# A change to a kernel

A Trainium2 kernel in Tile for eight cores. Each change is traced through the code before it is run; then its result is given, and at the end why.

## The inputs

From the reference program:

~~~python
kernel_name = 'mk_prb_d1_jaxref_r4_b561d4'
_drawn_inputs = setup_float32
def setup_float32(seed: int=0):
    np.random.seed(seed)
    _w = jnp.asarray
    def _L0_attn_setup():
        import jax, jax.numpy as jnp
        import numpy as np
        D_MODEL = 512
        NUM_HEADS = 16
        DK = D_MODEL // NUM_HEADS
        key = jax.random.key(0)
        kx, kq, kk, kv, ko = jax.random.split(key, 5)
        s = 1.0 / np.sqrt(D_MODEL)
        return {'x': jax.random.normal(kx, (4, 512, D_MODEL), dtype=jnp.float32), 'Wq': jax.random.normal(kq, (D_MODEL, D_MODEL), dtype=jnp.float32) * s, 'Wk': jax.random.normal(kk, (D_MODEL, D_MODEL), dtype=jnp.float32) * s, 'Wv': jax.random.normal(kv, (D_MODEL, D_MODEL), dtype=jnp.float32) * s, 'Wo': jax.random.normal(ko, (D_MODEL, D_MODEL), dtype=jnp.float32) * s}
    _L0_attn_in = _L0_attn_setup()
    def _L0_ffn_setup():
        import jax, jax.numpy as jnp
        import numpy as np
        B, S, H, I = (1, 64, 512, 1536)
        def _quantized_matmul(x, w, scale):
            wq = w.astype(jnp.float8_e4m3fn).astype(x.dtype)
            y = jnp.einsum('bsi,io->bso', x, wq)
            return y * scale
        key = jax.random.key(0)
        ks = jax.random.split(key, 7)
        return {'x': jax.random.normal(ks[0], (B, S, H), dtype=jnp.float32), 'gate_w': jax.random.normal(ks[1], (H, I), dtype=jnp.float32) * 0.02, 'up_w': jax.random.normal(ks[2], (H, I), dtype=jnp.float32) * 0.02, 'down_w': jax.random.normal(ks[3], (I, H), dtype=jnp.float32) * 0.02, 'gate_scale': jax.random.uniform(ks[4], (I,), dtype=jnp.float32, minval=0.5, maxval=1.5), 'up_scale': jax.random.uniform(ks[5], (I,), dtype=jnp.float32, minval=0.5, maxval=1.5), 'down_scale': jax.random.uniform(ks[6], (H,), dtype=jnp.float32, minval=0.5, maxval=1.5)}
    _L0_ffn_in = _L0_ffn_setup()
    _d = {'L0_attn_x': _L0_attn_in['x'], 'L0_attn_Wq': _L0_attn_in['Wq'], 'L0_attn_Wk': _L0_attn_in['Wk'], 'L0_attn_Wv': _L0_attn_in['Wv'], 'L0_attn_Wo': _L0_attn_in['Wo'], 'L0_ffn_gate_w': _L0_ffn_in['gate_w'], 'L0_ffn_up_w': _L0_ffn_in['up_w'], 'L0_ffn_down_w': _L0_ffn_in['down_w'], 'L0_ffn_gate_scale': _L0_ffn_in['gate_scale'], 'L0_ffn_up_scale': _L0_ffn_in['up_scale'], 'L0_ffn_down_scale': _L0_ffn_in['down_scale']}
    _x0 = _d['L0_attn_x']
    _d['L0_attn_x'] = jax.random.normal(jax.random.fold_in(jax.random.key(0), 1), (4, 1024, 512), dtype=_x0.dtype)
    del _x0
    return _d
def setup_float32(seed=0):
    import zlib
    import numpy as np
    out = dict(_drawn_inputs(seed))
    spreads = {}
    factors = {}
    for name, (base, spread) in spreads.items():
        noise = np.random.default_rng([zlib.crc32(name.encode()), seed]).standard_normal(out[name].shape)
        drawn = base * np.exp(spread * noise) if base else spread * noise
        out[name] = jnp.asarray(drawn.astype(out[name].dtype))
    for name, factor in factors.items():
        out[name] = (out[name] * factor).astype(out[name].dtype)
    return out
def setup_inputs():
    return {k: jnp.asarray(v).astype(jnp.bfloat16) for k, v in setup_float32(0).items()}
~~~

## The kernel

This version passes the check below.

~~~python
import contextlib
from concourse import mybir
import concourse.bass as bass
from concourse.masks import make_identity
from concourse.libnrt import PhysicalAddress, get_dma_mask_from_physical, logical_to_physical_core_id
BF = mybir.dt.bfloat16
F32 = mybir.dt.float32
I16 = mybir.dt.int16
I32 = mybir.dt.int32
AX = mybir.AxisListType
ALU = mybir.AluOpType
ACT = mybir.ActivationFunctionType
GROUPS = [list(range(8))]
def input_shard_spec():
    return {
        "L0_attn_x": (("core_a", "core_b"), None, None),
        "L0_attn_Wq": ("hbm", None),
        "L0_attn_Wk": ("hbm", None),
        "L0_attn_Wv": ("hbm", None),
        "L0_ffn_gate_w": (("core_a", "core_b"), "hbm"),
        "L0_ffn_up_w": (("core_a", "core_b"), "hbm"),
        "L0_ffn_down_w": (("core_a", "core_b"), "hbm"),
        "L0_ffn_gate_scale": ("hbm",),
        "L0_ffn_up_scale": ("hbm",),
        "L0_ffn_down_scale": ("hbm",),
    }
ROUNDS = {
    0: [[(0, 0, 0, 512)], [(1, 128, 0, 384), (3, 384, 384, 128)], [(2, 256, 0, 256)]],
    1: [[(0, 0, 0, 512)], [(1, 0, 0, 512)], [(2, 0, 0, 512)], [(3, 0, 0, 512)], [(4, 0, 0, 512)],
        [(5, 128, 0, 384), (7, 384, 384, 128)], [(6, 256, 0, 256)]],
}
def phys_of(arm, r):
    return logical_to_physical_core_id(arm.logical - arm.logical % 8 + r, arm.node_id_4, trn_type="TRN2")
def route(arm, src, dst):
    return get_dma_mask_from_physical(phys_of(arm, src), phys_of(arm, dst))
def ones_in(mask):
    return bin(mask).count("1")
def kernel(tc, ins, outs):
    with tc.manual_schedule(engines=None):
        kernel_body(tc, ins, outs)
def kernel_body(tc, ins, outs):
    nc = tc.nc
    x = ins["L0_attn_x"]
    out = outs[0]
    with contextlib.ExitStack() as st:
        sb = st.enter_context(tc.tile_pool(name="sb", bufs=1))
        work = st.enter_context(tc.tile_pool(name="work", bufs=3))
        ppool = st.enter_context(tc.tile_pool(name="pp", bufs=10))
        ps = st.enter_context(tc.tile_pool(name="ps", bufs=4, space=bass.MemoryType.PSUM))
        pss = st.enter_context(tc.tile_pool(name="pss", bufs=1, space=bass.MemoryType.PSUM))
        early_st = contextlib.ExitStack()
        early = early_st.enter_context(tc.tile_pool(name="early", bufs=1))
        x_sb = sb.tile([128, 8, 512], BF, name="x_sb")
        wnat = {n: early.tile([128, 2, 512], BF, name=n + "n") for n in ("Wq", "Wk", "Wv")}
        def loadx(eng, t, n):
            eng.dma_start(out=x_sb[:, t:t + n, :],
                          in_=x[0, 128 * t:128 * (t + n), :].rearrange("(t p) d -> p t d", p=128))
        def loadw(eng, n):
            eng.dma_start(out=wnat[n][:], in_=ins["L0_attn_" + n][:, :].rearrange("(t p) d -> p t d", p=128))
        loadx(nc.sync, 0, 1)
        loadx(nc.scalar, 1, 1)
        loadx(nc.sync, 2, 1)
        loadx(nc.scalar, 3, 1)
        loadw(nc.sync, "Wq")
        loadw(nc.scalar, "Wk")
        gl = early.tile([128, 768], BF, name="gl")
        ul = early.tile([128, 768], BF, name="ul")
        dl = early.tile([128, 3, 256], BF, name="dl")
        gsb = early.tile([128, 768], BF, name="gsb")
        usb = early.tile([128, 768], BF, name="usb")
        dsb = early.tile([128, 256], BF, name="dsb")
        won = early.tile([128, 4, 2, 256], BF, name="won")
        wo_v = ins["L0_attn_Wo"][:, :].rearrange("(t p) d -> p t d", p=128)
        loadx(nc.sync, 4, 2)
        loadx(nc.scalar, 6, 2)
        nc.sync.dma_start(out=gl[:], in_=ins["L0_ffn_gate_w"][:, :])
        nc.sync.dma_start(out=gsb[:], in_=ins["L0_ffn_gate_scale"][:].partition_broadcast(128))
        nc.sync.dma_start(out=ul[:], in_=ins["L0_ffn_up_w"][:, :])
        loadw(nc.sync, "Wv")
        nc.sync.dma_start(out=usb[:], in_=ins["L0_ffn_up_scale"][:].partition_broadcast(128))
        nc.sync.dma_start(out=dl[:], in_=ins["L0_ffn_down_w"][:, :].rearrange("(a p) d -> p a d", p=128))
        nc.sync.dma_start(out=dsb[:], in_=ins["L0_ffn_down_scale"][:].partition_broadcast(128))
        ident = sb.tile([128, 128], BF, name="ident")
        make_identity(nc, ident[:])
        mhalf = sb.tile([128, 1], F32, name="mhalf")
        nc.gpsimd.memset(mhalf[:], -0.5)
        warm = sb.tile([128, 1], F32, name="warm")
        nc.scalar.activation(out=warm[:], in_=mhalf[:], func=ACT.Exp)
        V = sb.tile([128, 8, 8, 33], BF, name="V")
        nc.gpsimd.memset(V[:, :, :, 32:33], 1.0)
        pid = nc.partition_id()
        h = pid % 2
        nc.sync.dma_start(out=won[:, :, 0, :], in_=wo_v[:, :, bass.ds(h * 256, 256)])
        nc.sync.dma_start(out=won[:, :, 1, :], in_=wo_v[:, :, bass.ds((1 - h) * 256, 256)])
        gq = sb.tile([128, 768], BF, name="gq")
        uq = sb.tile([128, 768], BF, name="uq")
        dq = sb.tile([128, 3, 256], BF, name="dq")
        gw = sb.tile([128, 8, 768], BF, name="gw")
        uw = sb.tile([128, 8, 768], BF, name="uw")
        dw = sb.tile([128, 8, 768], BF, name="dw")
        snd = [sb.tile([128, 256], BF, name=f"snd{j}") for j in range(4)]
        rcv = [sb.tile([128, 256], BF, name=f"rcv{j}") for j in range(4)]
        osb = [sb.tile([128, 512], BF, name=f"osb{j}") for j in range(4)]
        og = [sb.tile([128, 7, 512], BF, name=f"og{j}") for j in range(4)]
        shared = [t[:] for t in (gw, uw, dw, *rcv, *og)]
        cc = st.enter_context(tc.collective(replica_groups=GROUPS, shared_outs=shared, sems=12))
        def bcast(dst, src, k):
            cc.remote_dma_broadcast_einops(dst, src, remote_sem=cc.sems[k], repeat="R p f -> S p R f")
            cc.wait_inc(cc.sems[k], 16, acquire=[dst])
        def send(arm, dst_ap, src_ap, k, dst):
            me = arm.logical % 8
            pa = PhysicalAddress.from_phys(phys_of(arm, dst))
            cc.remote_dma(dst_ap, src_ap, remote_sem=cc.sems[k], pid=pa.pnc, routing_id=pa.rid,
                          dma_engine_mask=route(arm, me, dst))
        def evac(dst, src, eng):
            if eng == "v":
                nc.vector.tensor_copy(dst, src)
            else:
                nc.scalar.copy(dst, src)
        wT = {n: sb.tile([128, 4, 256], BF, name=n + "T") for n in wnat}
        WoT = sb.tile([128, 4, 512], BF, name="WoT")
        def transpose4(dst, src, eng):
            p = ps.tile([128, 4, 128], BF, name="tp", tag="ps")
            for k in range(4):
                nc.tensor.transpose(p[:, k, :], src[:, 128 * k:128 * k + 128], ident[:])
            evac(dst, p[:], eng)
        def transpose_w(n, o, eng):
            transpose4(wT[n][:, :, 128 * o:128 * o + 128], wnat[n][:, o, :], eng)
        def transpose_wo(o, eng):
            transpose4(WoT[:, :, 128 * o:128 * o + 128], won[:, o].rearrange("p s c -> p (s c)"), eng)
        xnT = sb.tile([128, 4, 1024], BF, name="xnT")
        xown = sb.tile([128, 4, 4, 128], BF, name="xown")
        mvs, rss, xns = {}, {}, {}
        s6s, ves = {}, {}
        def ln_stats(t):
            s6s[t] = work.tile([128, 6], F32, name="s6")
            nc.vector.bn_stats(s6s[t][:], x_sb[:, t, :])
        def ln_aggr(t):
            mvs[t] = work.tile([128, 2], F32, name="mv", bufs=4)
            nc.vector.bn_aggr(mvs[t][:], s6s[t][:])
        def ln_rstd(t):
            ve = work.tile([128, 1], F32, name="ve")
            nc.vector.tensor_scalar(ve[:], mvs[t][:, 1:2], 1e-5, None, op0=ALU.add)
            rss[t] = work.tile([128, 1], F32, name="rs", bufs=4)
            nc.gpsimd.tensor_tensor(rss[t][:], ve[:], mhalf[:], op=ALU.pow)
        def ln_norm(t):
            xns[t] = early.tile([128, 512], BF, name="xn", bufs=6)
            nc.vector.tensor_scalar(xns[t][:], x_sb[:, t, :], mvs[t][:, 0:1], rss[t][:], op0=ALU.subtract, op1=ALU.mult)
        def ln_t(t, eng):
            transpose4(xnT[:, :, 128 * t:128 * t + 128], xns[t][:], eng)
        QTT = sb.tile([128, 2048], BF, name="QTT")
        KTT = sb.tile([128, 2048], BF, name="KTT")
        QT = [QTT[:, 0:1024], QTT[:, 1024:2048]]
        KT = [KTT[:, 0:1024], KTT[:, 1024:2048]]
        def qk(n, dst, g, lo, w, eng):
            p = ps.tile([128, 512], F32, name="mm", tag="ps")
            for k in range(4):
                nc.tensor.matmul(p[:, 0:w], lhsT=wT[n][:, k, 128 * g:128 * g + 128], rhs=xnT[:, k, lo:lo + w],
                                 start=(k == 0), stop=(k == 3))
            evac(dst[g][:, lo:lo + w], p[:, 0:w], eng)
        def vproj(t, eng):
            p = ps.tile([128, 256], F32, name="mmv", tag="ps")
            for k in range(4):
                nc.tensor.matmul(p[:], lhsT=xnT[:, k, 128 * t:128 * t + 128], rhs=wT["Wv"][:, k, :],
                                 start=(k == 0), stop=(k == 3))
            evac(V[:, t, :, 0:32], p[:].rearrange("p (h d) -> p h d", h=8), eng)
        MAGIC = float(1.5 * 2.0 ** 20)
        qtmp = {}
        def quant_a(src, nm):
            e = early.tile([128, 768], I16, name="qe")
            nc.vector.tensor_scalar(e[:], src.bitcast(I16), 0x7F80, None, op0=ALU.bitwise_and)
            qtmp[nm] = e2 = early.tile([128, 768], BF, name="qe2", bufs=2)
            nc.vector.tensor_scalar(e2[:], e[:].bitcast(BF), 2.0 ** -6, MAGIC, op0=ALU.max, op1=ALU.mult)
        def quant_b(src, nm, eng):
            t = early.tile([128, 768], F32, name="qt")
            eng.tensor_tensor(t[:], src, qtmp[nm][:], op=ALU.add)
            qtmp[nm, "r"] = r = early.tile([128, 768], BF, name="qr")
            eng.tensor_tensor(r[:], t[:], qtmp[nm][:], op=ALU.subtract)
        def quant_c(dst, scale, nm):
            r = qtmp[nm, "r"]
            rv = r[:].rearrange("p (a c) -> p a c", a=3) if nm == "d" else r[:]
            nc.vector.tensor_tensor(dst, rv, scale, op=ALU.mult)
        Pt = {}
        def score_round(g, c, ri):
            rnd = ROUNDS[c][ri]
            s = pss.tile([128, 4, 512], F32, name="sc")
            for (kt, qo, po, w) in rnd:
                for hh in range(4):
                    r = slice(32 * hh, 32 * hh + 32)
                    nc.tensor.matmul(s[:, hh, po:po + w], lhsT=KT[g][r, 128 * kt:128 * kt + 128],
                                     rhs=QT[g][r, 512 * c + qo:512 * c + qo + w], start=True, stop=True)
            wt = sum(z[3] for z in rnd)
            pt = ppool.tile([128, 4, 512], BF, name="pt")
            nc.scalar.activation(out=pt[:, :, 0:wt], in_=s[:, :, 0:wt], func=ACT.Exp, scale=float(32 ** -0.5))
            for (kt, qo, po, w) in rnd:
                if kt >= 4 * c:
                    nc.gpsimd.affine_select(out=pt[:, :, po:po + 128], in_=pt[:, :, po:po + 128],
                                            pattern=[[0, 4], [1, 128]], compare_op=ALU.is_ge, fill=0.0,
                                            base=0, channel_multiplier=-1)
                Pt[g, c, kt] = (pt, po - qo)
        RC = sb.tile([128, 2, 8, 4, 1], F32, name="RC")
        an = sb.tile([128, 8, 2, 4, 32], BF, name="an")
        anf = an[:].rearrange("p t g h d -> p (t g h) d")
        def av(g, t0):
            c = t0 // 4
            p = ps.tile([128, 2, 4, 33], F32, name="av", tag="ps")
            for b in range(2):
                t = t0 + b
                for hh in range(4):
                    for kt in range(t + 1):
                        pt, d = Pt[g, c, kt]
                        q0 = 128 * (t - 4 * c) + d
                        nc.tensor.matmul(p[:, b, hh, :], lhsT=pt[:, hh, q0:q0 + 128], rhs=V[:, kt, 4 * g + hh, :],
                                         start=(kt == 0), stop=(kt == t))
            rc = RC[:, g, t0:t0 + 2]
            nc.vector.reciprocal(rc, p[:, :, :, 32:33])
            nc.vector.tensor_tensor(an[:, t0:t0 + 2, g], p[:, :, :, 0:32], rc.to_broadcast([128, 2, 4, 32]), op=ALU.mult)
        onec = sb.tile([128, 1], BF, name="onec")
        nc.gpsimd.memset(onec[:], 1.0)
        N_SUMS = 128 * 64
        def check_sums():
            rc = RC[:].rearrange("p g t h o -> p (g t h o)")
            lo = work.tile([128, 64], F32, name="lo")
            nc.vector.tensor_scalar(lo[:], rc, 1e-30, None, op0=ALU.is_ge)
            ok = work.tile([128, 64], BF, name="ok")
            nc.vector.scalar_tensor_tensor(ok[:], rc, 1e20, lo[:], op0=ALU.is_le, op1=ALU.mult)
            return ok
        def count_sums(ok):
            p = ps.tile([1, 64], F32, name="cnt", tag="ps")
            nc.tensor.matmul(p[:], lhsT=onec[:], rhs=ok[:], start=True, stop=True)
            cnt = work.tile([1, 1], I32, name="cnti")
            with nc.allow_low_precision("a count below 2**14"):
                nc.vector.tensor_reduce(cnt[:], p[:], axis=AX.X, op=ALU.add)
            return cnt
        def attention_true_max():
            sc = float(32 ** -0.5)
            ki = ppool.tile([128, 1024], I32, name="ki", tag="pt")
            nc.gpsimd.iota(ki[:], pattern=[[1, 1024]], base=0, channel_multiplier=-1)
            kp = ppool.tile([128, 1024], F32, name="kp", tag="pt")
            nc.vector.tensor_copy(kp[:], ki[:])
            with tc.For_i(0, 2, 1, hint_engines=()) as g:
                first = work.tile([128, 1], F32, name="first")
                nc.vector.memset(first[:], 0.0)
                with tc.For_i(0, 8, 1, hint_engines=()) as t:
                    pen = ppool.tile([128, 1024], F32, name="pen", tag="pt")
                    nc.vector.tensor_scalar(pen[:], kp[:], first[:], -3.0e38, op0=ALU.is_gt, op1=ALU.mult)
                    nc.vector.tensor_scalar(first[:], first[:], 128.0, None, op0=ALU.add)
                    for hh in range(4):
                        r = slice(32 * hh, 32 * hh + 32)
                        s = pss.tile([128, 2, 512], F32, name="sc")
                        sp = s[:].rearrange("p a b -> p (a b)")
                        qkh = ppool.tile([32, 1152], BF, name="qkh", tag="pt")
                        nc.vector.tensor_copy(qkh[:, 0:128], QTT[r, bass.ds(g * 1024 + t * 128, 128)])
                        nc.vector.tensor_copy(qkh[:, 128:1152], KTT[r, bass.ds(g * 1024, 1024)])
                        for c in range(2):
                            nc.tensor.matmul(s[:, c, :], lhsT=qkh[:, 0:128], rhs=qkh[:, 128 + 512 * c:640 + 512 * c],
                                             start=True, stop=True)
                        sf = ppool.tile([128, 1024], F32, name="sf", tag="pt")
                        nc.vector.tensor_tensor(sf[:], sp, pen[:], op=ALU.add)
                        nb = work.tile([128, 1], F32, name="nb")
                        nc.vector.tensor_reduce(nb[:], sf[:], axis=AX.X, op=ALU.max)
                        nc.vector.tensor_scalar(nb[:], nb[:], -sc, None, op0=ALU.mult)
                        pr = ppool.tile([128, 1024], BF, name="pr", tag="pt")
                        nc.scalar.activation(out=pr[:], in_=sf[:], func=ACT.Exp, scale=sc, bias=nb[:])
                        tp = ps.tile([128, 8, 128], BF, name="tpp", tag="ps")
                        for kt in range(8):
                            nc.tensor.transpose(tp[:, kt, :], pr[:, 128 * kt:128 * kt + 128], ident[:])
                        prT = ppool.tile([128, 8, 128], BF, name="prT", tag="pt")
                        nc.vector.tensor_copy(prT[:], tp[:])
                        pa = ps.tile([128, 33], F32, name="pa", tag="ps")
                        for kt in range(8):
                            nc.tensor.matmul(pa[:].unsqueeze(1), lhsT=prT[:, kt, :], rhs=V[:, kt, bass.ds(g * 4 + hh, 1), :],
                                             start=(kt == 0), stop=(kt == 7))
                        rc = work.tile([128, 1], F32, name="rc1")
                        nc.vector.reciprocal(rc[:], pa[:, 32:33])
                        nc.vector.tensor_scalar(anf[:, bass.ds(t * 8 + g * 4 + hh, 1), :], pa[:, 0:32].unsqueeze(1), rc[:], None,
                                                op0=ALU.mult)
        keep = {}
        def exchange(j):
            p = ps.tile([128, 2, 2, 128], BF, name="tpa", tag="ps")
            for b in range(2):
                for g in range(2):
                    nc.tensor.transpose(p[:, b, g, :], an[:, 2 * j + b, g].rearrange("p h d -> p (h d)"), ident[:])
            pv = p[:].rearrange("p b g q -> p b (g q)")
            keep[j] = late.tile([128, 256], BF, name=f"keep{j}")
            nc.vector.tensor_copy(snd[j][:].unsqueeze(1), pv[:, bass.ds(1 - h, 1), :])
            nc.vector.tensor_copy(keep[j][:].unsqueeze(1), pv[:, bass.ds(h, 1), :])
        def exchange_send(js):
            for arm in tc.SwitchCoreId([mybir.EngineType.Pool], n=256):
                me = arm.logical % 8
                for j in js:
                    send(arm, rcv[j][:], snd[j][:], 3 + j, me ^ 1)
                for j in js:
                    cc.wait_inc(cc.sems[3 + j], ones_in(route(arm, me ^ 1, me)), acquire=[rcv[j][:]])
        gwv = gw[:].rearrange("p (k s) c -> p k s c", k=4)
        uwv = uw[:].rearrange("p (k s) c -> p k s c", k=4)
        dwv = dw[:].rearrange("p (r s) (a c) -> p r a s c", r=4, a=3)
        xo = xown[:].rearrange("p k j t -> p k (j t)")
        hT = []
        pgs = {}
        def take_own(k):
            nc.vector.tensor_copy(xown[:, k].unsqueeze(2),
                                  xnT[:, k, :].rearrange("p (j s t) -> p j s t", j=4, s=2)[:, :, bass.ds(h, 1), :])
        def ffn_gate(m):
            hf, cc0 = m // 6, (m % 6) * 128
            pgs[m] = pg = ps.tile([128, 512], F32, name="mmg", tag="ps")
            for k in range(4):
                nc.tensor.matmul(pg[:], lhsT=gwv[:, k, hf, cc0:cc0 + 128], rhs=xo[:, k, :], start=(k == 0), stop=(k == 3))
            th = work.tile([128, 512], F32, name="th", bufs=2)
            nc.scalar.activation(out=th[:], in_=pg[:], func=ACT.Tanh, scale=0.5)
            sg = pgs[m] = work.tile([128, 512], F32, name="sg", bufs=2)
            nc.vector.scalar_tensor_tensor(sg[:], th[:], 1.0, pg[:], op0=ALU.add, op1=ALU.mult)
        def ffn_up(m):
            hf, cc0 = m // 6, (m % 6) * 128
            pu = ps.tile([128, 512], F32, name="mmu", tag="ps")
            for k in range(4):
                nc.tensor.matmul(pu[:], lhsT=uwv[:, k, hf, cc0:cc0 + 128], rhs=xo[:, k, :], start=(k == 0), stop=(k == 3))
            nc.vector.scalar_tensor_tensor(hT[m][:], pgs[m][:], 0.5, pu[:], op0=ALU.mult, op1=ALU.mult)
        def final(j, lo, w):
            p = ps.tile([128, 512], F32, name="mmo", tag="ps")
            pv = p[:, 0:w] if w < 512 else p[:].rearrange("p (s c) -> p s c", s=2)
            for m in range(12):
                rhs = dwv[:, m // 3, m % 3, lo // 256, :] if w < 512 else dwv[:, m // 3, m % 3, :, :]
                nc.tensor.matmul(pv, lhsT=hT[m][:, 128 * j:128 * j + 128], rhs=rhs, start=(m == 0), stop=False)
            for k in range(4):
                src = keep[j] if k < 2 else rcv[j]
                nc.tensor.matmul(p[:, 0:w], lhsT=src[:, 128 * (k % 2):128 * (k % 2) + 128], rhs=WoT[:, k, lo:lo + w],
                                 start=False, stop=(k == 3))
            nc.vector.tensor_tensor(osb[j][:, lo:lo + w].unsqueeze(1), p[:, 0:w].unsqueeze(1),
                                    x_sb[:, bass.ds(2 * j + h, 1), lo:lo + w], op=ALU.add)
        def out_send(j, lo, w, k):
            ov = out[:, 256 * j:256 * j + 256, lo:lo + w].rearrange("b (s p) d -> p b s d", p=128)
            hi = lo + w
            for arm in tc.SwitchCoreId([mybir.EngineType.Pool, mybir.EngineType.SP, mybir.EngineType.Activation], n=256):
                me = arm.logical % 8
                if me:
                    send(arm, og[j][:, me - 1, lo:hi], osb[j][:, lo:hi], k, 0)
                else:
                    cc.wait_entry_barrier(synchronizes=[])
                    cc.wait_inc(cc.sems[k], sum(ones_in(route(arm, r, 0)) for r in range(1, 8)), acquire=[og[j][:, :, lo:hi]])
                    nc.sync.dma_start(out=out[0, 256 * j:256 * j + 128, lo:hi], in_=osb[j][:, lo:hi])
                    nc.sync.dma_start(out=ov[:, 1:4, 0, :], in_=og[j][:, 1:7:2, lo:hi])
                    nc.scalar.dma_start(out=ov[:, :, 1, :], in_=og[j][:, 0:7:2, lo:hi])
        warm_ps = pss.tile([128, 4, 512], F32, name="sc")
        wv_ = warm_ps[:].rearrange("p a b -> p (a b)").bitcast(BF)
        def spin(n):
            for i in range(n):
                nc.tensor.transpose(wv_[:, 128 * (i % 8):128 * (i % 8) + 128], ident[:], ident[:])
        spin(32)
        ln_stats(0)
        ln_stats(1)
        ln_aggr(0)
        ln_stats(2)
        ln_rstd(0)
        ln_aggr(1)
        ln_rstd(1)
        ln_stats(3)
        ln_norm(0)
        ln_aggr(2)
        ln_norm(1)
        ln_rstd(2)
        ln_aggr(3)
        ln_rstd(3)
        ln_norm(2)
        ln_norm(3)
        ln_stats(4)
        ln_stats(5)
        ln_aggr(4)
        ln_stats(6)
        ln_rstd(4)
        ln_aggr(5)
        ln_rstd(5)
        transpose_w("Wq", 0, "s")
        spin(8)
        transpose_w("Wk", 0, "s")
        spin(4)
        ln_t(0, "s")
        spin(4)
        ln_t(1, "s")
        spin(6)
        transpose_w("Wq", 1, "s")
        transpose_w("Wk", 1, "s")
        qk("Wq", QT, 0, 0, 256, "s")
        ln_t(2, "s")
        qk("Wk", KT, 0, 0, 256, "s")
        ln_t(3, "s")
        qk("Wq", QT, 0, 256, 256, "s")
        qk("Wk", KT, 0, 256, 256, "s")
        ln_norm(4)
        ln_aggr(6)
        ln_stats(7)
        ln_rstd(6)
        ln_norm(5)
        ln_aggr(7)
        ln_rstd(7)
        ln_norm(6)
        quant_a(gl[:], "g")
        ln_norm(7)
        NPS, NP = 4, 10
        SEM = 0.12
        clk = {"pe": 10.0, "s": 10.0, "v": 12.6, "p": 12.0}
        slots = [0.0] * NPS
        slot_i = [0]
        psl = [0.0] * NP
        done = {("q", 0, 0): 10.5, ("k", 0, 0): 10.5, ("n", 4): 10.3, ("n", 5): 11.0, ("n", 6): 11.6, ("n", 7): 12.6, "ga": 12.3}
        INF = 1e9
        def dep(needs):
            return max([0.0] + [done.get(n, INF) for n in needs])
        class U:
            def __init__(self, name, fn, pe, ev, needs=(), after=0.0):
                self.name, self.fn, self.pe, self.ev, self.needs, self.after = name, fn, pe, ev, needs, after
            def start(self):
                return max(clk["pe"], dep(self.needs), slots[slot_i[0] % NPS], self.after)
            def emit(self):
                s0 = self.start()
                end = clk["pe"] = s0 + self.pe
                eng = min(self.ev, key=lambda e: max(clk[e], end + SEM) + self.ev[e])
                self.fn(eng)
                fin = clk[eng] = max(clk[eng], end + SEM) + self.ev[eng]
                slots[slot_i[0] % NPS] = fin + SEM
                slot_i[0] += 1
                done[self.name] = fin + SEM
        class Gate(U):
            def emit(self):
                s0 = self.start()
                end = clk["pe"] = s0 + self.pe
                self.fn("s")
                clk["s"] = max(clk["s"], end + SEM) + 0.48
                fin = clk["v"] = max(clk["v"], clk["s"] + SEM) + 0.6
                slots[slot_i[0] % NPS] = fin + SEM
                slot_i[0] += 1
                done[self.name] = end
                done[self.name + ("sg",)] = fin
        class Round:
            def __init__(self, g, c, r, i):
                self.g, self.c, self.r, self.i = g, c, r, i
                self.w = sum(z[3] for z in ROUNDS[c][r]) / 512
            def start(self):
                return max(clk["pe"], dep([("q", self.g, self.c), ("k", self.g, self.c)]), done.get("sc", 0.0), psl[self.i % NP])
            def emit(self):
                s0 = self.start()
                end = clk["pe"] = s0 + 0.2 + 0.27 * self.w
                score_round(self.g, self.c, self.r)
                fin = clk["s"] = max(clk["s"], end + SEM) + 0.13 + 1.63 * self.w
                done["sc"] = fin + SEM
                psl[self.i % NP] = INF
                for z in ROUNDS[self.c][self.r]:
                    if z[0] >= 4 * self.c:
                        fin = clk["p"] = max(clk["p"], fin + SEM) + 0.58
                    done["p", self.g, self.c, z[0]] = fin + SEM
                pslot[self.g, self.c].append(self.i % NP)
        pslot = {(g, c): [] for g in range(2) for c in range(2)}
        class AV(U):
            def emit(self):
                U.emit(self)
                _, g, t0 = self.name
                if t0 % 4 == 2:
                    for i in pslot[g, t0 // 4]:
                        psl[i] = clk["pe"] + SEM
        class B:
            def __init__(self, name, fn, eng, cost, needs=(), delay=0.0):
                self.name, self.fn, self.eng, self.cost, self.needs, self.delay = name, fn, eng, cost, needs, delay
            def start(self):
                return max(clk[self.eng], dep(self.needs))
            def emit(self):
                fin = clk[self.eng] = self.start() + self.cost
                self.fn()
                done[self.name] = fin + SEM + self.delay
        V512, V512F = {"v": 0.33, "s": 0.48}, {"v": 0.6, "s": 0.48}
        rounds = [Round(g, c, r, 0) for c in range(2) for g in range(2) for r in range(len(ROUNDS[c]))]
        for i, r in enumerate(rounds):
            r.i = i
        qu = lambda n, dst, g, c: U((n[1], g, c), lambda e: qk(n, dst, g, 512 * c, 512, e), 1.05, V512F,
                                    [("x", t) for t in range(4 * c, 4 * c + 4)])
        for t in range(4):
            done["x", t] = 9.0
        lnt = lambda t: U(("x", t), lambda e: ln_t(t, e), 0.27, V512, [("n", t)])
        vp = lambda t: U(("v", t), lambda e: vproj(t, e), 0.54, {"v": 0.33, "s": 0.32}, ["wv0", "wv1", ("x", t)])
        avu = lambda g, t0: AV(("av", g, t0), lambda e: av(g, t0), 0.1 * (2 * t0 + 3) + 0.1, {"v": 0.65},
                               [("p", g, t0 // 4, kt) for kt in range(t0 + 2)] + [("v", kt) for kt in range(t0 + 2)])
        units = [qu("Wq", QT, 1, 0), qu("Wk", KT, 1, 0)]
        units += [lnt(t) for t in range(4, 8)]
        units += [U(f"wv{o}", lambda e, o=o: transpose_w("Wv", o, e), 0.27, V512, after=11.0) for o in range(2)]
        units += [qu("Wq", QT, 0, 1), qu("Wk", KT, 0, 1)]
        units += [vp(t) for t in range(4)]
        units += [qu("Wq", QT, 1, 1), qu("Wk", KT, 1, 1)]
        units += [avu(g, t0) for g in range(2) for t0 in (0, 2)]
        units += [vp(t) for t in range(4, 8)]
        units += [U(("wo", o), lambda e, o=o: transpose_wo(o, e), 0.27, V512, after=16.0) for o in range(4)]
        units += [avu(g, t0) for g in range(2) for t0 in (4, 6)]
        for m in range(12):
            units.append(Gate(("fg", m), lambda e, m=m: ffn_gate(m), 1.05, None, ["gw", "late", "xo"]))
            units.append(U(("fu", m), lambda e, m=m: ffn_up(m), 1.05, {"v": 0.6}, ["uw", ("fg", m), ("fg", m)]))
        dlf = dl[:].rearrange("p a c -> p (a c)")
        dqf = dq[:].rearrange("p a c -> p (a c)")
        dscale = dsb[:].unsqueeze(1).to_broadcast([128, 3, 256])
        bg = [B("gb", lambda: quant_b(gl[:], "g", nc.gpsimd), "p", 3.4, ["ga"]),
              B("ua", lambda: quant_a(ul[:], "u"), "v", 0.7),
              B("gc", lambda: (quant_c(gq[:], gsb[:], "g"), bcast(gw[:], gq[:], 0)), "v", 0.47, ["gb"]),
              B("ub", lambda: quant_b(ul[:], "u", nc.gpsimd), "p", 3.4, ["ua", "gc"]),
              B("uc", lambda: (quant_c(uq[:], usb[:], "u"), bcast(uw[:], uq[:], 1)), "v", 0.47, ["ub"]),
               B("xo", lambda: [take_own(k) for k in range(4)], "v", 0.8, [("x", t) for t in range(4, 8)]),
               B("da", lambda: quant_a(dlf, "d"), "v", 0.7, ["xo", "uc"]),
               B("db", lambda: quant_b(dlf, "d", nc.vector), "v", 1.9, ["da"]),
               B("dc", lambda: (quant_c(dq[:], dscale, "d"), bcast(dw[:], dqf, 2)), "v", 0.47, ["db"])]
        def open_late():
            nonlocal late
            early_st.close()
            late = st.enter_context(tc.tile_pool(name="late", bufs=1, reuse_waits="tile"))
            hT.extend(late.tile([128, 512], BF, name=f"hT{m}") for m in range(12))
        late = None
        bg.append(B("late", open_late, "p", 0.0, ["dc"] + [("wo", o) for o in range(4)]))
        bgs = [[b for b in bg if b.eng == "v"], [b for b in bg if b.eng == "p"]]
        def attention_left():
            return rounds or any(u.name[0] == "av" for u in units)
        def tail_steps():
            ok = check_sums()
            yield
            yield
            cnt = count_sums(ok)
            slot_i[0] += 1
            yield
            yield
            n_ok = nc.values_load(cnt[:], min_val=0, max_val=N_SUMS)
            with tc.If(n_ok < N_SUMS):
                attention_true_max()
            for j in range(4):
                exchange(j)
            exchange_send([0, 1, 2, 3])
            yield
        steps = tail_steps()
        while rounds or units or any(bgs):
            if not attention_left():
                next(steps, None)
            if "gc" in done and "gw" not in done:
                done["gw"] = done["gc"] + 6.0
            if "uc" in done and "uw" not in done:
                done["uw"] = max(done["uc"] + 6.0, done["gw"] + 4.5)
            pick = None
            if rounds and rounds[0].start() <= clk["pe"] + 0.3:
                pick = rounds[0]
            else:
                cands = [u for u in units if u.start() < INF] + rounds[:1]
                cands = [u for u in cands if u.start() < INF]
                soon = [u for u in cands if u.start() <= clk["pe"] + 0.05]
                pick = soon[0] if soon else min(cands, key=lambda u: u.start(), default=None)
            t_pick = pick.start() if pick else INF
            ready = [b for b in bgs if b and b[0].start() < INF and b[0].start() <= t_pick + 0.8]
            if ready:
                ready[0].pop(0).emit()
                continue
            assert pick is not None
            (units if pick in units else rounds).remove(pick)
            pick.emit()
        for _ in steps:
            pass
        for j, lo, w, k in [(0, 0, 512, 7), (1, 0, 512, 8), (2, 0, 512, 9), (3, 0, 256, 10), (3, 256, 256, 11)]:
            final(j, lo, w)
            out_send(j, lo, w, k)
~~~

## The check

Each version is built for the chip and then run in the instruction-level simulator with its race detector on. The run must end, and the outputs must be finite and agree with the reference within bounds. A version can fail by a data race, a semaphore race, a deadlock, NaN or inf, wrong values, a read of memory that it has not written, or a refusal by the build. The simulator fills memory that was never written with NaN and refuses most reads of bytes that still belong to an earlier tile. Tile gives a tile its slot at its first write; tiles of one tag take their slots in the order in which the code first writes them, while other ready work may be reordered; a deadlock over slots is found when the kernel is built. The race detector takes semaphore waits and drains, with what follows from them, as order. Queue order serves between TensorE's matmuls and transposes, except in the row-tile case below; on another engine it does not order a compute instruction's write after an earlier compute instruction's read, whatever the distance. It also counts as data races, when nothing orders them, two engines on one PSUM bank and 32-partition quadrant, reads included; two matmuls from different row tiles of one tiling mode into one bank and quadrant; and two Pool instructions in which different Q7 cores both read or both write the same 16 partitions, the cores being counted from each operand's start partition. A wait on an engine's compute instruction covers its earlier compute instructions. Most reads of SBUF or PSUM bytes last written under another tensor's name are refused, padding included.

## Change 1, to the kernel above

~~~diff
--- before.py
+++ after.py
@@ -48,6 +48,7 @@
         ppool = st.enter_context(tc.tile_pool(name="pp", bufs=10))
         ps = st.enter_context(tc.tile_pool(name="ps", bufs=4, space=bass.MemoryType.PSUM))
         pss = st.enter_context(tc.tile_pool(name="pss", bufs=1, space=bass.MemoryType.PSUM))
+        qpool = st.enter_context(tc.tile_pool(name="qpool", bufs=1))
         early_st = contextlib.ExitStack()
         early = early_st.enter_context(tc.tile_pool(name="early", bufs=1))
         x_sb = sb.tile([128, 8, 512], BF, name="x_sb")
@@ -63,12 +64,13 @@
         loadx(nc.scalar, 3, 1)
         loadw(nc.sync, "Wq")
         loadw(nc.scalar, "Wk")
+        loadw(nc.sync, "Wv")
         gl = early.tile([128, 768], BF, name="gl")
         ul = early.tile([128, 768], BF, name="ul")
-        dl = early.tile([128, 3, 256], BF, name="dl")
+        dl = qpool.tile([128, 3, 256], BF, name="dl")
         gsb = early.tile([128, 768], BF, name="gsb")
         usb = early.tile([128, 768], BF, name="usb")
-        dsb = early.tile([128, 256], BF, name="dsb")
+        dsb = qpool.tile([128, 256], BF, name="dsb")
         won = early.tile([128, 4, 2, 256], BF, name="won")
         wo_v = ins["L0_attn_Wo"][:, :].rearrange("(t p) d -> p t d", p=128)
         loadx(nc.sync, 4, 2)
@@ -76,7 +78,6 @@
         nc.sync.dma_start(out=gl[:], in_=ins["L0_ffn_gate_w"][:, :])
         nc.sync.dma_start(out=gsb[:], in_=ins["L0_ffn_gate_scale"][:].partition_broadcast(128))
         nc.sync.dma_start(out=ul[:], in_=ins["L0_ffn_up_w"][:, :])
-        loadw(nc.sync, "Wv")
         nc.sync.dma_start(out=usb[:], in_=ins["L0_ffn_up_scale"][:].partition_broadcast(128))
         nc.sync.dma_start(out=dl[:], in_=ins["L0_ffn_down_w"][:, :].rearrange("(a p) d -> p a d", p=128))
         nc.sync.dma_start(out=dsb[:], in_=ins["L0_ffn_down_scale"][:].partition_broadcast(128))
@@ -103,7 +104,7 @@
         osb = [sb.tile([128, 512], BF, name=f"osb{j}") for j in range(4)]
         og = [sb.tile([128, 7, 512], BF, name=f"og{j}") for j in range(4)]
         shared = [t[:] for t in (gw, uw, dw, *rcv, *og)]
-        cc = st.enter_context(tc.collective(replica_groups=GROUPS, shared_outs=shared, sems=12))
+        cc = st.enter_context(tc.collective(replica_groups=GROUPS, shared_outs=shared, sems=15))
         def bcast(dst, src, k):
             cc.remote_dma_broadcast_einops(dst, src, remote_sem=cc.sems[k], repeat="R p f -> S p R f")
             cc.wait_inc(cc.sems[k], 16, acquire=[dst])
@@ -167,14 +168,14 @@
         MAGIC = float(1.5 * 2.0 ** 20)
         qtmp = {}
         def quant_a(src, nm):
-            e = early.tile([128, 768], I16, name="qe")
+            e = qpool.tile([128, 768], I16, name="qe")
             nc.vector.tensor_scalar(e[:], src.bitcast(I16), 0x7F80, None, op0=ALU.bitwise_and)
-            qtmp[nm] = e2 = early.tile([128, 768], BF, name="qe2", bufs=2)
+            qtmp[nm] = e2 = qpool.tile([128, 768], BF, name="qe2", bufs=2)
             nc.vector.tensor_scalar(e2[:], e[:].bitcast(BF), 2.0 ** -6, MAGIC, op0=ALU.max, op1=ALU.mult)
         def quant_b(src, nm, eng):
-            t = early.tile([128, 768], F32, name="qt")
+            t = qpool.tile([128, 768], F32, name="qt")
             eng.tensor_tensor(t[:], src, qtmp[nm][:], op=ALU.add)
-            qtmp[nm, "r"] = r = early.tile([128, 768], BF, name="qr")
+            qtmp[nm, "r"] = r = qpool.tile([128, 768], BF, name="qr")
             eng.tensor_tensor(r[:], t[:], qtmp[nm][:], op=ALU.subtract)
         def quant_c(dst, scale, nm):
             r = qtmp[nm, "r"]
@@ -247,8 +248,8 @@
                     nc.vector.tensor_scalar(first[:], first[:], 128.0, None, op0=ALU.add)
                     for hh in range(4):
                         r = slice(32 * hh, 32 * hh + 32)
-                        s = pss.tile([128, 2, 512], F32, name="sc")
-                        sp = s[:].rearrange("p a b -> p (a b)")
+                        s = pss.tile([128, 4, 512], F32, name="sc")
+                        sp = s[:, 0:2, :].rearrange("p a b -> p (a b)")
                         qkh = ppool.tile([32, 1152], BF, name="qkh", tag="pt")
                         nc.vector.tensor_copy(qkh[:, 0:128], QTT[r, bass.ds(g * 1024 + t * 128, 128)])
                         nc.vector.tensor_copy(qkh[:, 128:1152], KTT[r, bass.ds(g * 1024, 1024)])
@@ -262,14 +263,14 @@
                         nc.vector.tensor_scalar(nb[:], nb[:], -sc, None, op0=ALU.mult)
                         pr = ppool.tile([128, 1024], BF, name="pr", tag="pt")
                         nc.scalar.activation(out=pr[:], in_=sf[:], func=ACT.Exp, scale=sc, bias=nb[:])
-                        tp = ps.tile([128, 8, 128], BF, name="tpp", tag="ps")
+                        tp = s[:, 2, :].bitcast(BF).rearrange("p (a b) -> p a b", a=8)
                         for kt in range(8):
                             nc.tensor.transpose(tp[:, kt, :], pr[:, 128 * kt:128 * kt + 128], ident[:])
                         prT = ppool.tile([128, 8, 128], BF, name="prT", tag="pt")
-                        nc.vector.tensor_copy(prT[:], tp[:])
-                        pa = ps.tile([128, 33], F32, name="pa", tag="ps")
+                        nc.vector.tensor_copy(prT[:], tp)
+                        pa = s[:, 3, 0:33]
                         for kt in range(8):
-                            nc.tensor.matmul(pa[:].unsqueeze(1), lhsT=prT[:, kt, :], rhs=V[:, kt, bass.ds(g * 4 + hh, 1), :],
+                            nc.tensor.matmul(pa.unsqueeze(1), lhsT=prT[:, kt, :], rhs=V[:, kt, bass.ds(g * 4 + hh, 1), :],
                                              start=(kt == 0), stop=(kt == 7))
                         rc = work.tile([128, 1], F32, name="rc1")
                         nc.vector.reciprocal(rc[:], pa[:, 32:33])
@@ -310,17 +311,20 @@
             nc.scalar.activation(out=th[:], in_=pg[:], func=ACT.Tanh, scale=0.5)
             sg = pgs[m] = work.tile([128, 512], F32, name="sg", bufs=2)
             nc.vector.scalar_tensor_tensor(sg[:], th[:], 1.0, pg[:], op0=ALU.add, op1=ALU.mult)
-        def ffn_up(m):
+        held = []
+        def ffn_up(m, hold=False):
             hf, cc0 = m // 6, (m % 6) * 128
             pu = ps.tile([128, 512], F32, name="mmu", tag="ps")
             for k in range(4):
                 nc.tensor.matmul(pu[:], lhsT=uwv[:, k, hf, cc0:cc0 + 128], rhs=xo[:, k, :], start=(k == 0), stop=(k == 3))
-            nc.vector.scalar_tensor_tensor(hT[m][:], pgs[m][:], 0.5, pu[:], op0=ALU.mult, op1=ALU.mult)
+            def rest():
+                nc.vector.scalar_tensor_tensor(hT[m][:], pgs[m][:], 0.5, pu[:], op0=ALU.mult, op1=ALU.mult)
+            held.append(rest) if hold else rest()
         def final(j, lo, w):
             p = ps.tile([128, 512], F32, name="mmo", tag="ps")
             pv = p[:, 0:w] if w < 512 else p[:].rearrange("p (s c) -> p s c", s=2)
             for m in range(12):
-                rhs = dwv[:, m // 3, m % 3, lo // 256, :] if w < 512 else dwv[:, m // 3, m % 3, :, :]
+                rhs = dwv[:, m // 3, m % 3, lo // 256, lo % 256:lo % 256 + w] if w < 512 else dwv[:, m // 3, m % 3, :, :]
                 nc.tensor.matmul(pv, lhsT=hT[m][:, 128 * j:128 * j + 128], rhs=rhs, start=(m == 0), stop=False)
             for k in range(4):
                 src = keep[j] if k < 2 else rcv[j]
@@ -377,15 +381,16 @@
         ln_t(0, "s")
         spin(4)
         ln_t(1, "s")
-        spin(6)
-        transpose_w("Wq", 1, "s")
-        transpose_w("Wk", 1, "s")
+        spin(12)
         qk("Wq", QT, 0, 0, 256, "s")
         ln_t(2, "s")
         qk("Wk", KT, 0, 0, 256, "s")
         ln_t(3, "s")
+        spin(6)
         qk("Wq", QT, 0, 256, 256, "s")
         qk("Wk", KT, 0, 256, 256, "s")
+        transpose_w("Wq", 1, "s")
+        transpose_w("Wk", 1, "s")
         ln_norm(4)
         ln_aggr(6)
         ln_stats(7)
@@ -490,7 +495,7 @@
         units += [avu(g, t0) for g in range(2) for t0 in (4, 6)]
         for m in range(12):
             units.append(Gate(("fg", m), lambda e, m=m: ffn_gate(m), 1.05, None, ["gw", "late", "xo"]))
-            units.append(U(("fu", m), lambda e, m=m: ffn_up(m), 1.05, {"v": 0.6}, ["uw", ("fg", m), ("fg", m)]))
+            units.append(U(("fu", m), lambda e, m=m: ffn_up(m, hold[0]), 1.05, {"v": 0.6}, ["uw", ("fg", m), ("fg", m)]))
         dlf = dl[:].rearrange("p a c -> p (a c)")
         dqf = dq[:].rearrange("p a c -> p (a c)")
         dscale = dsb[:].unsqueeze(1).to_broadcast([128, 3, 256])
@@ -500,7 +505,7 @@
               B("ub", lambda: quant_b(ul[:], "u", nc.gpsimd), "p", 3.4, ["ua", "gc"]),
               B("uc", lambda: (quant_c(uq[:], usb[:], "u"), bcast(uw[:], uq[:], 1)), "v", 0.47, ["ub"]),
                B("xo", lambda: [take_own(k) for k in range(4)], "v", 0.8, [("x", t) for t in range(4, 8)]),
-               B("da", lambda: quant_a(dlf, "d"), "v", 0.7, ["xo", "uc"]),
+               B("da", lambda: quant_a(dlf, "d"), "v", 0.7, ["xo", "uc", ("fu", 3)]),
                B("db", lambda: quant_b(dlf, "d", nc.vector), "v", 1.9, ["da"]),
                B("dc", lambda: (quant_c(dq[:], dscale, "d"), bcast(dw[:], dqf, 2)), "v", 0.47, ["db"])]
         def open_late():
@@ -509,10 +514,11 @@
             late = st.enter_context(tc.tile_pool(name="late", bufs=1, reuse_waits="tile"))
             hT.extend(late.tile([128, 512], BF, name=f"hT{m}") for m in range(12))
         late = None
-        bg.append(B("late", open_late, "p", 0.0, ["dc"] + [("wo", o) for o in range(4)]))
+        bg.append(B("late", open_late, "p", 0.0, ["xo", "uc", "wv0", "wv1"] + [("wo", o) for o in range(4)]))
         bgs = [[b for b in bg if b.eng == "v"], [b for b in bg if b.eng == "p"]]
         def attention_left():
             return rounds or any(u.name[0] == "av" for u in units)
+        hold = [False]
         def tail_steps():
             ok = check_sums()
             yield
@@ -520,13 +526,17 @@
             cnt = count_sums(ok)
             slot_i[0] += 1
             yield
+            hold[0] = True
             yield
+            hold[0] = False
             n_ok = nc.values_load(cnt[:], min_val=0, max_val=N_SUMS)
             with tc.If(n_ok < N_SUMS):
                 attention_true_max()
             for j in range(4):
                 exchange(j)
             exchange_send([0, 1, 2, 3])
+            for fn in held:
+                fn()
             yield
         steps = tail_steps()
         while rounds or units or any(bgs):
@@ -554,6 +564,7 @@
             pick.emit()
         for _ in steps:
             pass
-        for j, lo, w, k in [(0, 0, 512, 7), (1, 0, 512, 8), (2, 0, 512, 9), (3, 0, 256, 10), (3, 256, 256, 11)]:
+        for k, (j, lo, w) in enumerate([(0, 0, 512), (1, 0, 256), (1, 256, 256), (2, 0, 256), (2, 256, 256), (3, 0, 256),
+                                        (3, 256, 128), (3, 384, 128)], 7):
             final(j, lo, w)
             out_send(j, lo, w, k)
~~~

### Trace

1. Hunks in order.
 - A pool `qpool`, bufs=1, opens below `early`.
 - The `Wv` load moves up on sync. `dl` and `dsb` move to `qpool`.
 - `sems=12` becomes 15.
 - `qe`, `qe2`, `qt`, `qr` move to `qpool`.
 - `attention_true_max` takes a four-bank `s`, with `tp` in bank 2 and `pa` in bank 3, and leaves tag `ps`.
 - `ffn_up` gains `hold`, which puts its VectorE read of `pu` into `held`.
 - `final` slices `rhs` by `lo % 256`.
 - The second-half transposes of Wq and Wk come after the four early `qk` calls, and the spins change.
 - `da` also needs `("fu", 3)`. `late` needs xo, uc, wv0, wv1 and wo, and no longer dc.
 - `tail_steps` sets `hold` for one trip and flushes `held` after the exchange.
 - The tail has eight pieces, on semaphores 7 to 14.

2. SBUF, bytes per partition.
 - `sb`: x_sb 8192, ident 256, three one-column tiles at 32 each (96), V 4224, gq/uq/dq 4608, gw/uw/dw 36864, snd 2048, rcv 2048, osb 4096, og 28672, wT 6144, WoT 4096, xnT 8192, xown 4096, QTT and KTT 8192, RC 256, an 4096. Total 126176.
 - `work`: the small tiles come to 832 with 32-byte padding, lo 768, ok 384, th 4096, sg 4096. Total 10176.
 - `pp`: 40960.
 - `qpool`: 1536+512+1536+3072+3072+1536 = 11264.
 - `early`: 6144 weights, 6144 for gl/ul/gsb/usb, 4096 won, 6144 xn = 22528.
 - The sum is 211104, against about 212992 usable by the Trainium skill's SBUF page. The moved 11264 bytes only change pool, so the peak is unchanged. `late` needs 12288+2048 = 14336, which fits in the 22528 that `early` frees.

3. Does `early_st.close()` now come before some use of an early tile? wnat Wq and Wk are read by transposes issued before the scheduling loop. Wv is covered by wv0 and wv1, and won by the four wo units. The xn tiles are read by `ln_t`, and xo needs x4 to x7. gl is read in gb and gsb in gc; ul is read in ub and usb in uc; the chain uc, ub, gc, gb covers all four. The d chain can run after the close, but dl, dsb, qe, qe2, qt and qr are now in `qpool`. All early accessors are issued before the close, and `reuse_waits="tile"` orders the hT writes after them.

4. Quantizer slots. `qr` has one buffer: gb writes it, gc reads it, and ub needs gc; da needs uc, so db writes after uc has read. `qe2` has two buffers, and the third tile (d) reuses g's, read last in gb. `qe` is read within its own `quant_a`. No wait points forward.

5. Can the host loop stall? da needs fu3, fu3 needs uw and fg3, and fg needs gw, xo and late. late needs uc, xo and wo. None of these needs dc, and the VectorE background order is ua, gc, uc, xo, da, db, dc, so xo precedes da. There is no cycle, and dc is emitted before the loop ends, hence before `final` reads dw.

6. Is `late` open when `exchange` calls `late.tile`? That is the fifth trip after the last av. By the cost model gb ends near 15.4 plus, gc near 16, ub near 20 and uc near 21; xo follows. The wo units are eligible from 16 and stand before the last av units. Twenty score rounds of up to 1.8 each on ScalarE keep attention going past 40. late therefore opens before attention ends.

7. Early PE order. `qk(..., 0, ...)` reads `wT[n][:, k, 0:128]`, written by `transpose_w(n, 0)`, which remains first. The o=1 halves are next read by the g=1 units, after their moved transposes. Each transpose is evacuated at once, so `ps` has no forward wait. The spins write only `warm_ps`, which nobody reads.

8. The fallback branch. `s` is 4×512×4 = 8 KiB, four banks; with four one-bank `ps` slots that is eight banks. `s[:, 2, :].bitcast(BF)` gives 1024 bf16, split 8×128, one full bank. `pa` is 33 fp32 in bank 3, where kt=0 starts the group; the Trainium skill's PSUM page limits the start flag's clearing to that bank, so banks 0 to 2 are untouched. Each read follows a write through the same tile `s`. Operands keep legal dtypes, and the transposes write even, contiguous runs.

9. How many `pu` tiles are held? The trips after attention run: next 1 `check_sums`; next 2 only a yield; next 3 `count_sums`; next 4 sets `hold[0] = True`; that trip emits one unit or background step; next 5 clears it. At most one `pu` is therefore held. If the unit is a Gate, none is.

10. Can the held `pu` lock `ps`? Four slots: one holds `pu`, whose reader `rest` follows all four `exchange` calls on VectorE. `exchange(0)` to `exchange(2)` can take the other three. Is `exchange(3)` forced onto the `pu` slot? Under a fixed rotation it would be the fourth tile after `pu`, and would wait on a read queued behind its own copies: a deadlock. The scheduler, however, allocates from a pool of free slots at first write, and by then the tiles of exchanges 0 to 2 have both their readers (`snd`, `keep`) issued. A reusable slot exists without `pu`. The branch no longer takes `ps` tiles, so the loops put no pressure on the held slot. This closes on free-pool allocation and is the residual risk.

11. The held read's other operand is `pgs[m]`, a `sg` tile with two buffers. No Gate is emitted between the hold and the flush, since both lie within consecutive trips and next 5 flushes before its pick. hT[m] is written before `final` reads it. A held fu3 would still be flushed; da only uses its name for pacing.

12. Tail. Piece (3, 384, 128) gives half 1 and columns 128:256; (3, 256, 128) gives half 1, 0:128; (1, 256, 256) gives half 1, 0:256. These match `WoT[:, k, lo:lo+w]` and `x_sb[..., lo:lo+w]`. The pieces cover 512 columns of every j once. Indices 7 to 14 make 15 semaphores with 0 to 6, one per piece, so no wait counts another piece's increments. The receive `acquire` and the DMAs use the same `lo:hi`.

13. Every core issues the dw broadcast at the same place in its program relative to the exchange, because the cost model does not depend on the core. Its semaphore is still 2 and its wait 16. Its source `dq` is written by `quant_c` just before.

14. Weighing. Buffer lifetimes, indices and semaphore counts close. The riskiest access is the held `pu` across four `ps` tiles; it closes on free-slot allocation, with three slots remaining and each exchange tile's readers issued before the next tile. The forecast is a pass, with a slot deadlock at build as the main alternative.

Verdict before the run: it passes the check (chance of passing: 75 in 100).

### Result

The version passed the check.

## Why change 1 passed

A near version deadlocked:

~~~text
concourse.bass_interp.DeadlockException: Deadlock detected!
Tile tpp_1338 (needed by I-1301, BassTileConditionalBlock from kernel.py::533) is waiting for a slot of tag 'ps' of pool 'ps' (bufs=4); only 1 of that tag's slots is held (by mmu_1282), but this control-flow block can't start until as many are free as its body uses.
If the tiles on a line above must be live at the same time, raise bufs= for their tag or give some of them another tag.
Core 0, ins I-1470, InstMatmult from kernel.py::284 deadlocked waiting for instruction I-1432, InstTensorScalarPtr from kernel.py::277 to complete in instruction I-1470
[cut]
~~~

From that version to this one:

~~~diff
--- before.py
+++ after.py
@@ -249,6 +249,6 @@
                     for hh in range(4):
                         r = slice(32 * hh, 32 * hh + 32)
-                        s = pss.tile([128, 2, 512], F32, name="sc")
-                        sp = s[:].rearrange("p a b -> p (a b)")
+                        s = pss.tile([128, 4, 512], F32, name="sc")
+                        sp = s[:, 0:2, :].rearrange("p a b -> p (a b)")
                         qkh = ppool.tile([32, 1152], BF, name="qkh", tag="pt")
                         nc.vector.tensor_copy(qkh[:, 0:128], QTT[r, bass.ds(g * 1024 + t * 128, 128)])
@@ -264,12 +264,12 @@
                         pr = ppool.tile([128, 1024], BF, name="pr", tag="pt")
                         nc.scalar.activation(out=pr[:], in_=sf[:], func=ACT.Exp, scale=sc, bias=nb[:])
-                        tp = ps.tile([128, 8, 128], BF, name="tpp", tag="ps")
+                        tp = s[:, 2, :].bitcast(BF).rearrange("p (a b) -> p a b", a=8)
                         for kt in range(8):
                             nc.tensor.transpose(tp[:, kt, :], pr[:, 128 * kt:128 * kt + 128], ident[:])
                         prT = ppool.tile([128, 8, 128], BF, name="prT", tag="pt")
-                        nc.vector.tensor_copy(prT[:], tp[:])
-                        pa = ps.tile([128, 33], F32, name="pa", tag="ps")
+                        nc.vector.tensor_copy(prT[:], tp)
+                        pa = s[:, 3, 0:33]
                         for kt in range(8):
-                            nc.tensor.matmul(pa[:].unsqueeze(1), lhsT=prT[:, kt, :], rhs=V[:, kt, bass.ds(g * 4 + hh, 1), :],
+                            nc.tensor.matmul(pa.unsqueeze(1), lhsT=prT[:, kt, :], rhs=V[:, kt, bass.ds(g * 4 + hh, 1), :],
                                              start=(kt == 0), stop=(kt == 7))
                         rc = work.tile([128, 1], F32, name="rc1")
~~~

The change was most fragile where `held.append(rest) if hold else rest()` leaves one `pu` tile of tag `ps` unread across the fallback `tc.If`. Its reader runs only at `for fn in held:`, after all four `exchange` calls.

The deciding rule comes from the message: a control-flow block "can't start until as many are free as its body uses". In the near version the body took `tpp` and `pa` from `ps`. Four unrolled heads write eight such tiles over four slots, and the block could not start with three free, so it demanded all four. `mmu_1282` held one.

The rest of the cycle is likely this. I-1470 is the transpose in `exchange`, which waits for I-1432, the branch's write of `anf`. The held read stands behind the exchange copies on VectorE, and only that read would free the slot. The block therefore waited for something behind itself, even though on these inputs the branch may not be taken.

The passing lines are `tp = s[:, 2, :].bitcast(BF)...` and `pa = s[:, 3, 0:33]`, made possible by `s = pss.tile([128, 4, 512], F32, name="sc")`. The body now needs no `ps` slot. The exchanges can use the other three, each of which is freed by its `snd` and `keep` copies.

On a chip. No chip run of this version is shown, and a pass in the simulator leaves that open.

The trace in hindsight. The forecast was right. Step 10 decided it with "The branch no longer takes `ps` tiles", but only as an aside about "pressure". The fact that one held slot blocks the whole `If` is missing, and step 14 ranks the exchange tiles as the main risk instead. Step 10's free-slot allocation for the four exchanges rested on a reading of the builder; the pass settles that it suffices here.

Step 6 is false in "gb ends near 15.4 plus": `done["ga"]` is 12.3 and the cost 3.4, so it ends at 15.7 or later. Its conclusion is unaffected.

The byte total of 211104, the eight PSUM banks, the five `next` trips, the single held `pu` and semaphores 7 to 14 all recount correctly.

To carry over. When a change defers the read of a pooled tile past a `tc.If`, check whether the block's body, taken or not, uses slots of the same tag. When all the tiles of that tag that its body uses are first written in it, as here, the block can start only when as many slots of that tag are free as its body uses, so a held tile whose reader is kept behind the block by a fixed order, as `tc.manual_schedule` does here, deadlocks it if the slots left are too few.
